# A change to a kernel

A Trainium2 kernel in raw Bass. Each change is traced through the code before it is run; then its result is given, and at the end why.

## The inputs

From the reference program:

~~~python
kernel_name = 'mk_seq_postln_d1_jaxref_r4_20a0b9'
_drawn_inputs = setup_inputs
def setup_inputs(seed: int=0):
    np.random.seed(seed)
    _w = jnp.asarray
    def _L0_attn_setup():
        import jax, jax.numpy as jnp
        import numpy as np
        HIDDEN = 512
        KEY = 512
        EPS = 1e-05
        key = jax.random.key(seed)
        k1, k2, k3 = jax.random.split(key, 3)
        B, S = (4, 512)
        x = jax.random.normal(k1, (B, S, HIDDEN), dtype=jnp.float32)
        bq = 1.0 / np.sqrt(HIDDEN)
        qkv = jax.random.uniform(k2, (HIDDEN, KEY * 3), minval=-bq, maxval=bq, dtype=jnp.float32)
        bo = 1.0 / np.sqrt(KEY)
        o_proj = jax.random.uniform(k3, (KEY, HIDDEN), minval=-bo, maxval=bo, dtype=jnp.float32)
        gamma = jnp.ones((HIDDEN,), dtype=jnp.float32)
        beta = jnp.zeros((HIDDEN,), dtype=jnp.float32)
        return {'x': x, 'qkv': qkv, 'o_proj': o_proj, 'gamma': gamma, 'beta': beta}
    _L0_attn_in = _L0_attn_setup()
    def _L0_ffn_setup():
        import jax, jax.numpy as jnp
        import numpy as np
        TOP_K = 2
        key = jax.random.key(seed)
        ks = jax.random.split(key, 5)
        B, S, D, INTER, E = (4, 512, 512, 512, 8)
        x = jax.random.normal(ks[0], (B, S, D), dtype=jnp.float32)
        w1 = jax.random.normal(ks[1], (INTER, D), dtype=jnp.float32) * (1.0 / np.sqrt(D))
        w3 = jax.random.normal(ks[2], (INTER, INTER), dtype=jnp.float32) * (1.0 / np.sqrt(INTER))
        w2 = jax.random.normal(ks[3], (D, INTER), dtype=jnp.float32) * (1.0 / np.sqrt(INTER))
        wr = jax.random.normal(ks[4], (E, D), dtype=jnp.float32) * (1.0 / np.sqrt(D))
        return {'x': x, 'w1': w1, 'w3': w3, 'w2': w2, 'wr': wr}
    _L0_ffn_in = _L0_ffn_setup()
    _d = {'L0_attn_x': _L0_attn_in['x'], 'L0_attn_qkv': _L0_attn_in['qkv'], 'L0_attn_o_proj': _L0_attn_in['o_proj'], 'L0_attn_gamma': _L0_attn_in['gamma'], 'L0_attn_beta': _L0_attn_in['beta'], 'L0_ffn_w1': _L0_ffn_in['w1'], 'L0_ffn_w3': _L0_ffn_in['w3'], 'L0_ffn_w2': _L0_ffn_in['w2'], 'L0_ffn_wr': _L0_ffn_in['wr']}
    _x0 = _d['L0_attn_x']
    _d['L0_attn_x'] = jax.random.normal(jax.random.fold_in(jax.random.key(seed), 1), (4, 2048, 512), dtype=_x0.dtype)
    del _x0
    return _d
def setup_inputs(seed=0):
    import zlib
    import numpy as np
    out = dict(_drawn_inputs(seed))
    spreads = {'L0_attn_gamma': (1.0, 0.6), 'L0_attn_beta': (0.0, 0.504)}
    factors = {'L0_attn_qkv': 3.067, 'L0_attn_o_proj': 2.912, 'L0_ffn_w1': 8.0, 'L0_ffn_wr': 8.0}
    for name, (base, spread) in spreads.items():
        noise = np.random.default_rng([zlib.crc32(name.encode()), seed]).standard_normal(out[name].shape)
        drawn = base * np.exp(spread * noise) if base else spread * noise
        out[name] = jnp.asarray(drawn.astype(out[name].dtype))
    for name, factor in factors.items():
        out[name] = (out[name] * factor).astype(out[name].dtype)
    return out
~~~

## The kernel

This version passes the check below. Parts that the changes do not touch are left out, as marked.

~~~python
from contextlib import ExitStack
import concourse.bass as bass
from concourse import mybir
from concourse.alu_op_type import AluOpType as ALU
F32 = mybir.dt.float32
F32R = mybir.dt.float32r
BF16 = mybir.dt.bfloat16
U32 = mybir.dt.uint32
ACT = mybir.ActivationFunctionType
AX = mybir.AxisListType
P = 128
D = 512
DC = D // P
EPS = 1e-5
MASKED = -3.0e38
E = 8
TOP_K = 2
DMA = 16
def attention_mlp(nc, x, wq_t, wk_t, wv_t, wo, gamma, beta, w1_t, w3_t, w2_t, wr_t, out):
    B, S = 4, x.shape[0] // 4
    TILES = S // P
    GROUP = 4
    GROUPS = TILES // GROUP
    SCALE = float(D) ** -0.5
# ... lines 25 to 28 left out
    SLOTS = 3
    def uses(slot, tiles=TILES):
        return len(range(slot, tiles, SLOTS))
    BEFORE = [sum(chunks(u) for u in range(t)) for t in range(TILES + 1)]
    CHUNKS = BEFORE[TILES]
    x1_scratch = nc.dram_tensor("x1_scratch", [B * S, D], F32, kind="Internal").ap()
    with ExitStack() as whole:
        def sb(name, shape, dt=F32, ctx=whole):
            return ctx.enter_context(nc.sbuf_tensor(name, shape, dt))
        def sem(name):
            return whole.enter_context(nc.semaphore(name))
        psum = whole.enter_context(nc.psum_tensor("psum", [P, 8, 512], F32))
# ... lines 41 to 45 left out
        gamma_sb = sb("gamma_sb", [P, DC])
        beta_sb = sb("beta_sb", [P, DC])
        stage01 = ExitStack()
        whole.enter_context(stage01)
        m_hi = sb("m_hi", [P, DC, D], F32R)
        m_lo = sb("m_lo", [P, DC, D], F32R)
        wvo_hi = sb("wvo_hi", [P, DC, D], F32R)
        wvo_lo = sb("wvo_lo", [P, DC, D], F32R)
        w1_hi, w1_lo, w3_hi, w3_lo = m_hi, m_lo, wvo_hi, wvo_lo
        xin = sb("xin", [P, 2, D])
        stats = sb("stats", [P, 2, 6])
# ... lines 57 to 76 stand in the diff
        rowmax4 = sb("rowmax4", [P, 4], F32, stage01)
        rowmax = sb("rowmax", [P, 1], F32, stage01)
        bias = sb("bias", [P, 2], F32, stage01)
# ... lines 80 to 85 stand in the diff
        XBANK = 7
        consts_memset = sem("consts_memset")
        consts_ready = sem("consts_ready")
        half_ready = sem("half_ready")
        affine_loaded = sem("affine_loaded")
        weights_loaded = [sem(f"weights_loaded{i}") for i in range(4)]
        weights_hi = sem("weights_hi")
        weights_split = sem("weights_split")
        fold_done = sem("fold_done")
        fold_hi = sem("fold_hi")
        fold_split = sem("fold_split")
# ... lines 97 to 102 stand in the diff
        g_hi_ready = sem("g_hi_ready")
        g_ready = sem("g_ready")
# ... lines 105 to 107 left out
        scores_ready = sem("scores_ready")
        bias_ready = sem("bias_ready")
        probs_ready = sem("probs_ready")
        probs_turned = sem("probs_turned")
        pt_hi_ready = sem("pt_hi_ready")
        pt_ready = sem("pt_ready")
        pv_done = sem("pv_done")
        res_loaded = [sem(f"res_loaded{i}") for i in range(SLOTS)]
# ... lines 116 to 118 left out
        x1_stored = [sem(f"x1_stored{i}") for i in range(SLOTS)]
        out_ready = sem("out_ready")
        out_stored = sem("out_stored")
# ... lines 122 to 126 left out
        XUNITS = 4
# ... lines 128 to 134 left out
        stage2 = ExitStack()
        whole.enter_context(stage2)
        x1_in = sb("x1_in", [P, 2, GROUP, D], F32, stage2)
        x1t_hi = sb("x1t_hi", [P, DC, GROUP * P], F32R, stage2)
        x1t_lo = sb("x1t_lo", [P, DC, GROUP * P], F32R, stage2)
        h1_hi = sb("h1_hi", [P, DC, GROUP * P], F32R, stage2)
# ... lines 141 to 150 stand in the diff
        lmax = sb("lmax", [P, GROUP], F32, stage2)
        shifted = sb("shifted", [P, GROUP, E], F32, stage2)
# ... lines 153 to 160 stand in the diff
        best_at_f = sb("best_at_f", [P, GROUP, 8], F32, stage2)
        chosen = sb("chosen", [P, TOP_K, GROUP, E], F32, stage2)
        picked = sb("picked", [P, GROUP, E], F32, stage2)
        kept = sb("kept", [P, GROUP, E], F32, stage2)
# ... lines 165 to 168 left out
        acc_sb = sb("acc_sb", [P, D], F32, stage2)
# ... lines 170 to 176 left out
        LOGIT = 4
        LOGIT_T = 5
        ACC = 7
        FINAL = 6
        fold_memset = sem("fold_memset")
# ... lines 182 to 194 left out
        x1t_hi_ready = sem("x1t_hi_ready")
        x1t_ready = sem("x1t_ready")
        h1_product = sem("h1_product")
        h1_hi_ready = sem("h1_hi_ready")
        h1_ready = sem("h1_ready")
        h2_product = sem("h2_product")
        h2_hi_ready = sem("h2_hi_ready")
        h2_ready = sem("h2_ready")
        logits_product = sem("logits_product")
        logits_copied = sem("logits_copied")
        logits_turned = sem("logits_turned")
# ... lines 206 to 212 left out
        acc_turned = sem("acc_turned")
# ... lines 214 to 216 left out
        rows_variance = sem("rows_variance")
# ... lines 218 to 223 stand in the diff
            o = psum[:, bank, 0:n]
            pe.matmul(o, ws, ms, start=first, stop=False, skip_group_check=True)
# ... lines 226 to 232 stand in the diff
            for s in start_at_one:
                sp.sem_inc(s, 1)
            for i, w in enumerate((wq_t, wk_t, wv_t, wo)):
                sp.dma_start(raw[i][:], w.rearrange("(c p) n -> p c n", p=P)).then_inc(weights_loaded[i], DMA)
                if i == 1:
                    sp.dma_start(gamma_sb[:], gamma).then_inc(affine_loaded, DMA)
                    sp.dma_start(beta_sb[:], beta).then_inc(affine_loaded, DMA)
            with sp.Fori(0, B) as b:
                def store_x1(t):
                    sp.wait_ge(x1_ready, b * TILES + t + 1)
                    sp.dma_start(x1_scratch[bass.ds(b * S + t * P, P), :], tok[:, t % SLOTS, :]).then_inc(x1_stored[t % SLOTS], DMA)
                def store_out(t):
                    sp.wait_ge(out_ready, b * TILES + t + 1)
                    sp.dma_start(out[bass.ds(b * S + t * P, P), :], outb[:]).then_inc(out_stored, DMA)
# ... lines 247 to 273 left out
        def _(pool):
# ... lines 275 to 278 left out
            for m in (ident, ident_bf):
                pool.affine_select(out=m[:], in_=m[:], compare_op=ALU.not_equal, fill=1.0, base=0,
                                   pattern=[[-1, P]], channel_multiplier=1).then_inc(consts_ready, 1)
            pool.affine_select(out=mask_bf[:], in_=mask_bf[:], compare_op=ALU.is_ge, fill=MASKED, base=0,
                               pattern=[[-1, P]], channel_multiplier=1).then_inc(consts_ready, 1)
            pool.memset(minus_half[:], -0.5).then_inc(half_ready, 1)
            pool.wait_ge(half_ready, 1)
            def inverse_root(b, n, a=0, z=2):
                pool.wait_ge(variance_ready, FIRST_NORMS + b * NORMS + n)
                pool.tensor_tensor(rstd[:, a:z], var_eps[:, a:z], minus_half[:, 0:z - a], ALU.pow).then_inc(rstd_ready, 1)
            def batch(b, last):
                n = 0
                for t in range(TILES):
                    if t % GROUP == 1 and t < TILES - GROUP:
                        n += 1
                        inverse_root(b, n)
# ... lines 295 to 307 stand in the diff
                inverse_root(0, n + 1 - FIRST_NORMS)
# ... lines 309 to 321 stand in the diff
            pool.memset(euler[:], 2.718281828459045).then_inc(euler_ready, 1)
# ... lines 323 to 326 left out
            pool.wait_ge(rows_variance, 1)
# ... lines 328 to 348 stand in the diff
                    if n // 2 + 1 < TILES // 2:
                        load_x(b, n // 2 + 1)
                    else:
# ... lines 352 to 363 stand in the diff
                    act.activation(g_hi[:, j, :], psum[:, j, :], ACT.Copy).then_inc(g_hi_ready, 1)
            def project_v(b, g):
                for j in range(GROUP):
                    act.wait_ge(v_projected, b * TILES + GROUP * g + j + 1)
                    act.activation(v_hi[:, GROUP * g + j, :], psum[:, turn_bank(v_use(g, j)), :], ACT.Copy).then_inc(v_hi_ready, 1)
            def exp(b, t, c):
                if c == 0:
                    act.wait_ge(bias_ready, b * TILES + t + 1)
                if t:
                    act.wait_ge(probs_turned, 1 + b * CHUNKS + min(BEFORE[t - 1] + c + 1, BEFORE[t]))
                w = width(t, c)
                act.activation(probs[:, 512 * c:512 * c + w], psum[:, c, 0:w], ACT.Exp, bias=bias[:, t % 2:t % 2 + 1],
                               scale=SCALE, accum_out=sums4[:, t % 2, c:c + 1]).then_inc(probs_ready, 1)
            def exp_first(b):
# ... lines 378 to 380 left out
                act.activation(probs[:, 0:w], psum[:, 0, 0:w], ACT.Exp, bias=bias[:, 0:1],
                               scale=SCALE, accum_out=sums4[:, 0, 0:1]).then_inc(probs_ready, 1)
# ... lines 383 to 396 left out
            def batch(b, last):
                for t in range(TILES):
# ... lines 399 to 438 left out
                    if last and t == TILES - 2:
                        act.wait_ge(scores_ready, B * CHUNKS)
                        for i in range(SLOTS):
                            act.wait_ge(x1_stored[i], 1 + uses(i, 2 * GROUP) * DMA)
                        for i in range(2):
# ... lines 444 to 451 stand in the diff
            with act.Fori(0, B - 1) as b:
                batch(b, False)
            batch(B - 1, True)
            def turn_x1(i, c):
                act.wait_ge(x1_turned, i * DC + c + 1)
                act.activation(x1t_hi[:, c, :], psum[:, c, :], ACT.Copy).then_inc(x1t_hi_ready, 1)
            def silu(bank, n, hi, done):
# ... lines 459 to 464 stand in the diff
                        act.wait_ge(h2_ready, 1 + i * 4)
# ... lines 466 to 473 stand in the diff
                for n in range(GROUP):
# ... lines 475 to 478 left out
                    if n < 2:
                        act.wait_ge(h1_ready, i * 4 + 3 + n)
# ... lines 481 to 490 left out
            act.activation(acc_sb[:], psum[:, ACC, :], ACT.Copy).then_inc(acc_copied, 1)
            for c in range(DC):
                act.wait_ge(acc_turned, c + 1)
                act.activation(acc_t[:, c, :], psum[:, c, 0:P], ACT.Copy).then_inc(acc_t_ready, 1)
        @block.vector
# ... lines 496 to 509 stand in the diff
            at_batch = [0]
# ... lines 511 to 528 left out
            def norm_x(b, pair):
                for s in range(2):
                    dve.wait_ge(x_loaded[s], b * (TILES // 2 * DMA) + (pair + 1) * DMA)
# ... lines 532 to 534 left out
                normalised(1, xin[:, 1, :], xin[:, 1, :]).then_inc(x_normed, 1)
# ... lines 536 to 544 stand in the diff
                    dve.tensor_tensor(g_lo[:, j, :], psum[:, j, :], g_hi[:, j, :], ALU.subtract).then_inc(g_ready, 1)
            def split_v(b, g, tiles=(0, GROUP)):
                for j in range(*tiles):
                    dve.wait_ge(v_hi_ready, b * TILES + GROUP * g + j + 1)
                    dve.tensor_tensor(v_lo[:, GROUP * g + j, :], psum[:, turn_bank(v_use(g, j)), :],
                                      v_hi[:, GROUP * g + j, :], ALU.subtract).then_inc(v_ready, 1)
            def split_probs(b, t, c):
                n, w = BEFORE[t] + c, width(t, c)
                dve.wait_ge(pt_hi_ready, b * CHUNKS + n + 1)
                dve.tensor_tensor(pt_lo[:, n % 2, 0:w], psum[:, turn_bank(turn_use(t, c)), 0:w],
                                  pt_hi[:, n % 2, 0:w], ALU.subtract).then_inc(pt_ready, 1)
            def chunk_max(b, t, c):
                dve.wait_ge(scores_ready, b * CHUNKS + BEFORE[t] + c + 1)
# ... lines 558 to 567 left out
            def residual(b, t):
                dve.wait_ge(pv_done, 1 + b * CHUNKS + BEFORE[t + 1])
                dve.wait_ge(res_doubled, b * TILES + t + 1)
                y = tok[:, t % SLOTS, :]
                dve.scalar_tensor_tensor(out=y, in0=psum[:, ATTN, :], scalar=rinv[:, t % 2:t % 2 + 1], in1=y,
                                         op0=ALU.mult, op1=ALU.add).then_inc(attn_read, 1)
            def behind_statistics(b, t):
                if t < TILES:
                    dve.wait_ge(attn_read, 1 + b * TILES + t + 1)
                if t:
                    dve.wait_ge(x1_ready, b * TILES + t)
                statistics(0 if t < TILES else 1, 2 if t else 1, lambda s: tok[:, (t - s) % SLOTS, :])
            def behind_apply(b, t):
                roots()
                if t < TILES:
                    y = tok[:, t % SLOTS, :]
                    normalised(0, y, y).then_inc(x1_ready, 1)
                if t:
                    dve.wait_ge(out_stored, 1 + b * (TILES * DMA) + (t - 1) * DMA)
                    normalised(1, outb[:], tok[:, (t - 1) % SLOTS, :]).then_inc(out_ready, 1)
# ... lines 588 to 592 left out
            def batch(b, last):
                at_batch[0] = b
                count[0], norms[0] = FIRST_OWN, FIRST_NORMS
                for t in range(TILES):
# ... lines 597 to 625 left out
                    if t:
                        behind_apply(b, t - 1)
                    if chunks(t) > 2:
# ... lines 629 to 634 stand in the diff
                        split_x(b, g + 1, 3)
                        split_g(b, g + 1)
                        split_v(b, g + 1)
                    if more and k == 0:
                        split_x(b, g + 1, 1)
                    if k == 3 and g + 2 < GROUPS:
                        norm_x(b, 2 * (g + 2))
                    if k == 3 and g + 2 == GROUPS and not last:
                        norm_x(b + 1, 0)
                    if t == TILES - 2 and not last:
                        norm_x(b + 1, 1)
# ... lines 646 to 684 stand in the diff
            split_v(0, 0)
            assert count[0] == FIRST_OWN and norms[0] == FIRST_NORMS
            with dve.Fori(0, B - 1) as b:
                batch(b, False)
            batch(B - 1, True)
            dve.wait_ge(iota_ready, 1)
            ROUTE = 14
            def group(i, last):
# ... lines 693 to 697 left out
                def spread(a):
                    return a.unsqueeze(2).to_broadcast([P, GROUP, E])
                def split_x1(c):
                    dve.wait_ge(x1t_hi_ready, (i + 1) * DC + c + 1)
                    dve.tensor_tensor(x1t_lo[:, c, :], psum[:, c, :], x1t_hi[:, c, :], ALU.subtract).then_inc(x1t_ready, 1)
# ... lines 703 to 718 stand in the diff
                mine(dve.tensor_tensor(route[:], expo[:], spread(erec[:]), ALU.mult))
# ... lines 720 to 724 left out
                for t in range(GROUP):
                    at = dve.max_index(best_at[:, t, :], best[:, t, :], route[:, t, :])
# ... lines 727 to 749 left out
            dve.wait_ge(rows_loaded, DMA)
            dve.wait_ge(rows_product, 1)
            done = NG * ROUTE
            dve.tensor_tensor(rows[:], rows[:], psum[0:E, FINAL, :], ALU.add).then_inc(rown, 1)
# ... lines 754 to 759 left out
            dve.wait_ge(rows_rstd, 1)
# ... lines 761 to 782 stand in the diff
                        at = 256 * k + P * tile
# ... lines 784 to 795 stand in the diff
            def project_v(b, g):
                for j in range(GROUP):
                    tile = GROUP * g + j
                    free_turn_bank(b, v_use(g, j))
                    at = slice(tile * P, (tile + 1) * P)
# ... lines 801 to 804 left out
            def free_turn_bank(b, n):
                n -= 2
                if n < 0:
                    pe.wait_ge(pt_ready, 1 + b * CHUNKS)
                    return
                for g in range(GROUPS):
                    if v_use(g, 0) <= n <= v_use(g, GROUP - 1):
                        pe.wait_ge(v_ready, b * TILES + GROUP * g + n - v_use(g, 0) + 1)
                        return
# ... lines 814 to 826 stand in the diff
                        pe.matmul(psum[:, c, w - P:w], ident_bf[:], mask_bf[:], start=False, stop=False, skip_group_check=True)
                last.then_inc(scores_ready, 1)
            def turn_probs(b, t, c):
                n = turn_use(t, c)
                pe.wait_ge(probs_ready, 1 + b * CHUNKS + BEFORE[t] + c + 1)
# ... lines 832 to 835 left out
                last.then_inc(probs_turned, 1)
            def attend(b, t, c):
# ... lines 838 to 844 left out
                for k in range(blocks):
                    at = slice(k * P, (k + 1) * P)
# ... lines 847 to 850 left out
            def batch(b, last):
                for t in range(TILES):
# ... lines 853 to 882 left out
                    if more and k == 0:
                        turn_x(b, g + 1, 1)
                    if more and k == 2:
                        project_g(b, g + 1)
# ... lines 887 to 894 stand in the diff
            with pe.Fori(0, B - 1) as b:
                batch(b, False)
            batch(B - 1, True)
            def turn_x1(i, c):
                for t in range(GROUP):
                    last = pe.transpose(psum[:, c, t * P:(t + 1) * P], slot_of(i)[:, t, c * P:(c + 1) * P], ident[:])
# ... lines 901 to 904 left out
            def gate(i, n, before=False):
                if n == 0:
                    pe.wait_ge(gates_ready, 2 * i + 2)
                pe.wait_ge(h2_ready, 1 + i * 4 + (0 if before else n + 1))
# ... lines 909 to 917 stand in the diff
                    for c in range(DC):
                        last = split_product(pe, n, w1_hi[:, c, cols], w1_lo[:, c, cols], x1t_hi[:, c, :], x1t_lo[:, c, :], c == 0, c == DC - 1)
# ... lines 920 to 947 stand in the diff
                        for c in (2, 3):
# ... lines 949 to 952 left out
            pe.wait_ge(x1_loaded[0], DMA)
            pe.wait_ge(probs_ready, 1 + B * CHUNKS)
# ... lines 955 to 966 left out
            def loads(i, parity_):
                return (NG // 2) * DMA
# ... lines 969 to 971 left out
            pe.drain().then_inc(acc_done, 1)
# ... lines 973 to 979 stand in the diff
                last = pe.matmul(psum[:, FINAL, :], acc_t[:, c, :], w2_sb[:, c, :], start=(c == 0), stop=(c == DC - 1))
# ... lines 981 to 1007 left out
~~~

## The check

Each version is built for the chip and then run in the instruction-level simulator with its race detector on. The run must end, and the outputs must be finite and agree with the reference within bounds. A version can fail by a data race, a semaphore race, a deadlock, NaN or inf, wrong values, a read of memory that it has not written, or a refusal by the build. The simulator fills memory that was never written with NaN and refuses most reads of bytes that still belong to an earlier tile.

## Change 1, to the kernel above

~~~diff
--- before.py
+++ after.py
@@ -57,20 +57,8 @@
         meanvar = sb("meanvar", [P, 2, 2])
         var_eps = sb("var_eps", [P, 2])
         rstd = sb("rstd", [P, 2])
-        setup = ExitStack()
-        raw = [sb(f"raw{i}", [P, DC, D], F32, setup) for i in range(4)]
-        raw_hi = [sb(f"raw_hi{i}", [P, DC, D], F32R, setup) for i in range(4)]
-        raw_lo = [sb(f"raw_lo{i}", [P, DC, D], F32R, setup) for i in range(4)]
-        setup.close()
         xt_hi = sb("xt_hi", [P, DC, S], F32R, stage01)
         xt_lo = sb("xt_lo", [P, DC, S], F32R, stage01)
-        v_hi = sb("v_hi", [P, TILES, D], F32R, stage01)
-        v_lo = sb("v_lo", [P, TILES, D], F32R, stage01)
-        g_hi = sb("g_hi", [P, DC, GROUP * P], F32R, stage01)
-        g_lo = sb("g_lo", [P, DC, GROUP * P], F32R, stage01)
-        probs = sb("probs", [P, S], F32, stage01)
-        pt_hi = sb("pt_hi", [P, 2, GROUP * P], F32R, stage01)
-        pt_lo = sb("pt_lo", [P, 2, GROUP * P], F32R, stage01)
         affine = sb("affine", [P, 512], F32, stage01)
         tok = sb("tok", [P, SLOTS, D], F32, stage01)
         outb = sb("outb", [P, D], F32, stage01)
@@ -80,6 +68,18 @@
         sums4 = sb("sums4", [P, 2, 4], F32, stage01)
         rowsum = sb("rowsum", [P, 1], F32, stage01)
         rinv = sb("rinv", [P, 2], F32, stage01)
+        setup = ExitStack()
+        raw = [sb(f"raw{i}", [P, DC, D], F32, setup) for i in range(4)]
+        raw_hi = [sb(f"raw_hi{i}", [P, DC, D], F32R, setup) for i in range(4)]
+        raw_lo = [sb(f"raw_lo{i}", [P, DC, D], F32R, setup) for i in range(4)]
+        setup.close()
+        v_hi = sb("v_hi", [P, TILES, D], F32R, stage01)
+        v_lo = sb("v_lo", [P, TILES, D], F32R, stage01)
+        g_hi = sb("g_hi", [P, DC, GROUP * P], F32R, stage01)
+        g_lo = sb("g_lo", [P, DC, GROUP * P], F32R, stage01)
+        probs = sb("probs", [P, S], F32, stage01)
+        pt_hi = sb("pt_hi", [P, 2, GROUP * P], F32R, stage01)
+        pt_lo = sb("pt_lo", [P, 2, GROUP * P], F32R, stage01)
         stage01.close()
         TURN0 = 4
         ATTN = 6
@@ -97,6 +97,7 @@
         x_loaded = [sem(f"x_loaded{i}") for i in range(2)]
         x_normed = sem("x_normed")
         x_turned = sem("x_turned")
+        affine_ready = sem("affine_ready")
         xt_hi_ready = sem("xt_hi_ready")
         xt_ready = sem("xt_ready")
         g_projected = sem("g_projected")
@@ -141,10 +142,14 @@
         h1_lo = sb("h1_lo", [P, DC, GROUP * P], F32R, stage2)
         wr_s = sb("wr_s", [P, DC, P], F32R, stage2)
         gates_s = sb("gates_s", [P, GROUP, P], F32R, stage2)
+        h2_hi = sb("h2_hi", [P, 2, D], F32R, stage2)
+        h2_lo = sb("h2_lo", [P, 2, D], F32R, stage2)
+        wr_raw = sb("wr_raw", [P, DC, E], F32, stage2)
+        taken = 2 * GROUP * D + 4 * DC * GROUP * P + DC * P + GROUP * P + 4 * D + DC * E
+        sb("not_yet_free", [P, 2 * DC * S - taken + (2 + SLOTS) * D + 64], F32, stage2)
         act_f = sb("act_f", [P, 2, D], F32, stage2)
         logits_t = sb("logits_t", [P, GROUP * P], F32, stage2)
-        wr_raw = sb("wr_raw", [P, DC, E], F32, stage2)
-        fold = sb("fold", [P, P], F32, stage2)
+        fold_rows = sb("fold_rows", [P, P], F32, stage2)
         expert_f = sb("expert_f", [P, GROUP, E], F32, stage2)
         euler = sb("euler", [P, GROUP, E], F32, stage2)
         logits = sb("logits", [P, GROUP, E], F32, stage2)
@@ -153,8 +158,6 @@
         expo = sb("expo", [P, GROUP, E], F32, stage2)
         esum = sb("esum", [P, GROUP], F32, stage2)
         erec = sb("erec", [P, GROUP], F32, stage2)
-        h2_hi = sb("h2_hi", [P, 2, D], F32R, stage2)
-        h2_lo = sb("h2_lo", [P, 2, D], F32R, stage2)
         route = sb("route", [P, GROUP, E], F32, stage2)
         best = sb("best", [P, GROUP, 8], F32, stage2)
         best_at = sb("best_at", [P, GROUP, 8], U32, stage2)
@@ -218,6 +221,8 @@
         rows_rstd = sem("rows_rstd")
         rows_ready = sem("rows_ready")
         rows_stored = sem("rows_stored")
+        def fold_bank(n):
+            return n if n < 7 else 0
         def h2_bank(n):
             return (n + 2) % 4
         def split_product(pe, bank, ws, w_lo, ms, m_lo_, first, last, n=512):
@@ -226,7 +231,7 @@
             pe.matmul(o, w_lo, ms, start=False, stop=False, skip_group_check=True)
             return pe.matmul(o, ws, m_lo_, start=False, stop=last, skip_group_check=True)
         block = whole.enter_context(nc.Block())
-        start_at_one = [*x1_stored, out_stored, xt_ready, xt_hi_ready, probs_turned, pv_done, probs_ready, pt_ready,
+        start_at_one = [*x1_stored, out_stored, xt_ready, affine_ready, probs_turned, pv_done, probs_ready, pt_ready,
                         attn_read, h2_ready, h1_hi_ready, h2_hi_ready, logits_copied]
         @block.sync
         def _(sp):
@@ -295,13 +300,16 @@
                     if t:
                         n += 1
                         inverse_root(b, n, 0, 2 if t > 1 else 1)
-                    if (t % GROUP == 3 and t < TILES - 1 and not (last and t > TILES - 2 * GROUP)) or (t >= TILES - 2 and not last):
+                    if (t % GROUP == 3 and t < TILES - 1 and not (last and t > TILES - 2 * GROUP)) or (t == TILES - 2 and not last):
                         n += 1
                         inverse_root(b, n)
                     slot = t % SLOTS
                     pool.wait_ge(res_loaded[slot], b * (uses(slot) * DMA) + (t // SLOTS + 1) * DMA)
                     pool.tensor_tensor(tok[:, slot, :], tok[:, slot, :], tok[:, slot, :], ALU.add).then_inc(res_doubled, 1)
                 inverse_root(b, n + 1)
+                if not last:
+                    n += 1
+                    inverse_root(b, n + 1)
                 inverse_root(b, n + 2, 1, 2)
                 assert last or n + 2 == NORMS
             for n in range(FIRST_NORMS):
@@ -309,13 +317,13 @@
             with pool.Fori(0, B - 1) as b:
                 batch(b, False)
             batch(B - 1, True)
-            pool.wait_ge(scores_ready, B * CHUNKS)
-            pool.memset(fold[:], 0.0).then_inc(fold_memset, 1)
+            pool.wait_ge(pv_done, 1 + B * CHUNKS)
+            pool.memset(fold_rows[:], 0.0).then_inc(fold_memset, 1)
             pool.wait_ge(fold_memset, 1)
-            pool.affine_select(out=fold[:], in_=fold[:], compare_op=ALU.not_equal, fill=1.0, base=0,
+            pool.affine_select(out=fold_rows[:], in_=fold_rows[:], compare_op=ALU.not_equal, fill=1.0, base=0,
                                pattern=[[-1, P]], channel_multiplier=1).then_inc(fold_memset, 1)
             pool.wait_ge(fold_memset, 2)
-            pool.affine_select(out=fold[:], in_=fold[:], compare_op=ALU.not_equal, fill=1.0, base=-E,
+            pool.affine_select(out=fold_rows[:], in_=fold_rows[:], compare_op=ALU.not_equal, fill=1.0, base=-E,
                                pattern=[[-1, P]], channel_multiplier=1).then_inc(fold_ready, 1)
             pool.iota(expert_f[:], pattern=[[0, GROUP], [1, E]], base=0, channel_multiplier=0,
                       allow_small_or_imprecise_dtypes=True).then_inc(iota_ready, 1)
@@ -328,21 +336,20 @@
             pool.tensor_tensor(rrstd[:], rvar_eps[:], minus_half[0:E, 0:1], ALU.pow).then_inc(rows_rstd, 1)
         @block.scalar
         def _(act):
-            for i in range(4):
-                act.wait_ge(weights_loaded[i], DMA)
+            def weights_to_hi(pair):
                 for c in range(DC):
-                    act.activation(raw_hi[i][:, c, :], raw[i][:, c, :], ACT.Copy).then_inc(weights_hi, 1)
-            for n in range(2 * DC):
-                hi = m_hi if n < DC else wvo_hi
-                act.wait_ge(fold_done, n + 1)
-                act.activation(hi[:, n % DC, :], psum[:, n, :], ACT.Copy).then_inc(fold_hi, 1)
-            act.wait_ge(affine_loaded, 2 * DMA)
+                    for i in (2 * pair, 2 * pair + 1):
+                        act.wait_ge(weights_loaded[i], DMA)
+                        act.activation(raw_hi[i][:, c, :], raw[i][:, c, :], ACT.Copy).then_inc(weights_hi, 1)
+            def fold_to_hi(pair):
+                for n in range(pair * DC, (pair + 1) * DC):
+                    act.wait_ge(fold_done, n + 1)
+                    act.activation((m_hi, wvo_hi)[pair][:, n % DC, :], psum[:, fold_bank(n), :], ACT.Copy).then_inc(fold_hi, 1)
             def load_x(b, pair):
                 for slot in range(2):
                     act.dma_start(xin[:, slot, :], x[bass.ds(b * S + (2 * pair + slot) * P, P), :]).then_inc(x_loaded[slot], DMA)
             def turn_x(b, g, u, more=True):
                 n = g * XUNITS + u
-                at = (GROUP * g + 2 * (u // 2)) * P
                 act.wait_ge(xt_ready, 1 + b * (GROUPS * XUNITS) + n)
                 act.wait_ge(x_turned, b * (GROUPS * XUNITS) + n + 1)
                 if u % 2 == 1 and more:
@@ -352,12 +359,9 @@
                         load_x(b + 1, 0)
                 for k in range(2):
                     c = 2 * (u % 2) + k
-                    src = psum[:, XBANK, 256 * k:256 * (k + 1)]
-                    act.activation(affine[:, 256 * k:256 * (k + 1)], src, ACT.Identity,
-                                   bias=beta_sb[:, c:c + 1], scale=gamma_sb[:, c:c + 1])
-                    last = act.activation(xt_hi[:, c, at:at + 256], src, ACT.Identity,
-                                          bias=beta_sb[:, c:c + 1], scale=gamma_sb[:, c:c + 1])
-                last.then_inc(xt_hi_ready, 1)
+                    last = act.activation(affine[:, 256 * k:256 * (k + 1)], psum[:, XBANK, 256 * k:256 * (k + 1)],
+                                          ACT.Identity, bias=beta_sb[:, c:c + 1], scale=gamma_sb[:, c:c + 1])
+                last.then_inc(affine_ready, 1)
             def project_g(b, g):
                 for j in range(DC):
                     act.wait_ge(g_projected, b * (GROUPS * DC) + g * DC + j + 1)
@@ -444,8 +448,15 @@
                             act.dma_start(x1_in[:, i], x1_scratch[i * 512:(i + 1) * 512, :].rearrange("(t p) d -> p t d", p=P)).then_inc(x1_loaded[i], DMA)
                         act.dma_start(wr_raw[:], wr_t.rearrange("(c p) n -> p c n", p=P)).then_inc(wr_loaded, DMA)
             load_x(0, 0)
-            for u in range(XUNITS):
-                turn_x(0, 0, u)
+            weights_to_hi(0)
+            act.wait_ge(affine_loaded, 2 * DMA)
+            turn_x(0, 0, 0)
+            turn_x(0, 0, 1)
+            weights_to_hi(1)
+            fold_to_hi(0)
+            turn_x(0, 0, 2)
+            turn_x(0, 0, 3)
+            fold_to_hi(1)
             project_g(0, 0)
             exp(0, 0, 0)
             project_v(0, 0)
@@ -459,6 +470,8 @@
                 act.activation(act_f[:, n % 2, :], psum[:, bank, :], ACT.Silu)
                 act.activation(hi, psum[:, bank, :], ACT.Silu).then_inc(done, 1)
             def group(i, last):
+                act.wait_ge(logits_product, i + 1)
+                act.activation(logits_t[:], psum[:, LOGIT, :], ACT.Copy).then_inc(logits_copied, 1)
                 for n in range(DC):
                     act.wait_ge(h1_product, i * 4 + n + 1)
                     if n < 2:
@@ -466,8 +479,6 @@
                     else:
                         act.wait_ge(h1_ready, i * 4 + n - 1)
                     silu(n, n, h1_hi[:, n, :], h1_hi_ready)
-                act.wait_ge(logits_product, i + 1)
-                act.activation(logits_t[:], psum[:, LOGIT, :], ACT.Copy).then_inc(logits_copied, 1)
                 if not last:
                     turn_x1(i + 1, 0)
                     turn_x1(i + 1, 1)
@@ -496,14 +507,17 @@
         def _(dve):
             def carry_wait():
                 dve.memset(unused[:], 0.0)
-            for i in range(4):
+            def weights_to_lo(pair):
                 for c in range(DC):
-                    dve.wait_ge(weights_hi, i * DC + c + 1)
-                    dve.tensor_tensor(raw_lo[i][:, c, :], raw[i][:, c, :], raw_hi[i][:, c, :], ALU.subtract).then_inc(weights_split, 1)
-            for n in range(2 * DC):
-                hi, lo = (m_hi, m_lo) if n < DC else (wvo_hi, wvo_lo)
-                dve.wait_ge(fold_hi, n + 1)
-                dve.tensor_tensor(lo[:, n % DC, :], psum[:, n, :], hi[:, n % DC, :], ALU.subtract).then_inc(fold_split, 1)
+                    for k in range(2):
+                        i = 2 * pair + k
+                        dve.wait_ge(weights_hi, pair * 2 * DC + 2 * c + k + 1)
+                        dve.tensor_tensor(raw_lo[i][:, c, :], raw[i][:, c, :], raw_hi[i][:, c, :], ALU.subtract).then_inc(weights_split, 1)
+            def fold_to_lo(pair):
+                hi, lo = ((m_hi, m_lo), (wvo_hi, wvo_lo))[pair]
+                for n in range(pair * DC, (pair + 1) * DC):
+                    dve.wait_ge(fold_hi, n + 1)
+                    dve.tensor_tensor(lo[:, n % DC, :], psum[:, fold_bank(n), :], hi[:, n % DC, :], ALU.subtract).then_inc(fold_split, 1)
             FIRST_OWN = 2 * FIRST_NORMS + 1
             OWN = 2 * NORMS + TILES * 3 + (TILES - GROUP)
             count, norms = [0], [0]
@@ -536,9 +550,13 @@
             def split_x(b, g, u):
                 at = (GROUP * g + 2 * (u // 2)) * P
                 c = 2 * (u % 2)
-                dve.wait_ge(xt_hi_ready, 1 + b * (GROUPS * XUNITS) + g * XUNITS + u + 1)
-                dve.tensor_tensor(xt_lo[:, c:c + 2, at:at + 256], affine[:].rearrange("p (k n) -> p k n", k=2),
-                                  xt_hi[:, c:c + 2, at:at + 256], ALU.subtract).then_inc(xt_ready, 1)
+                n = b * (GROUPS * XUNITS) + g * XUNITS + u + 1
+                value = affine[:].rearrange("p (k n) -> p k n", k=2)
+                dve.wait_ge(affine_ready, 1 + n)
+                dve.tensor_copy(xt_hi[:, c:c + 2, at:at + 256], value).then_inc(xt_hi_ready, 1)
+                dve.wait_ge(xt_hi_ready, n)
+                dve.tensor_tensor(xt_lo[:, c:c + 2, at:at + 256], value, xt_hi[:, c:c + 2, at:at + 256],
+                                  ALU.subtract).then_inc(xt_ready, 1)
             def split_g(b, g):
                 for j in range(DC):
                     dve.wait_ge(g_hi_ready, b * (GROUPS * DC) + g * DC + j + 1)
@@ -629,6 +647,8 @@
                         split_probs(b, t, 2)
                     if t == TILES - 1 and not last:
                         split_g(b + 1, 0)
+                    if t == TILES - 1 and last:
+                        start_stage2()
                     if chunks(t) > 3:
                         split_probs(b, t, 3)
                     if more and k == 2:
@@ -646,39 +666,50 @@
                     first = TILES - 1 - GROUP
                     if last and first <= t < TILES - 1:
                         split_w13(2 * (t - first))
-                if not last:
+                if last:
+                    residual(b, TILES - 1)
+                    split_first_x1()
+                    behind_statistics(b, TILES - 1)
+                    behind_apply(b, TILES - 1)
+                else:
                     row_bias(b + 1, 0)
-                    split_v(b + 1, 0, (0, 2))
+                    residual(b, TILES - 1)
+                    behind_statistics(b, TILES - 1)
+                    split_v(b + 1, 0, (0, 1))
+                    behind_apply(b, TILES - 1)
+                    split_v(b + 1, 0, (1, 2))
                     norm_x(b + 1, 2)
-                residual(b, TILES - 1)
-                if last:
-                    start_stage2()
-                else:
-                    split_v(b + 1, 0, (2, GROUP))
-                behind_statistics(b, TILES - 1)
-                behind_apply(b, TILES - 1)
+                    split_v(b + 1, 0, (2, 3))
                 behind_statistics(b, TILES)
                 behind_apply(b, TILES)
+                if not last:
+                    split_v(b + 1, 0, (3, 4))
                 assert last or (count[0] == FIRST_OWN + OWN and norms[0] == FIRST_NORMS + NORMS)
             def start_stage2():
+                dve.wait_ge(scores_ready, B * CHUNKS)
                 dve.memset(wr_s[:].bitcast(F32), 0.0).then_inc(zeros_ready, 1)
                 dve.memset(gates_s[:].bitcast(F32), 0.0).then_inc(zeros_ready, 1)
                 dve.memset(h2_hi[:].bitcast(F32), 0.0).then_inc(zeros_ready, 1)
                 dve.memset(h2_lo[:].bitcast(F32), 0.0).then_inc(zeros_ready, 1)
                 dve.wait_ge(zeros_ready, 4)
-                for c in range(DC):
-                    dve.wait_ge(x1t_hi_ready, c + 1)
-                    dve.tensor_tensor(x1t_lo[:, c, :], psum[:, c, :], x1t_hi[:, c, :], ALU.subtract).then_inc(x1t_ready, 1)
                 dve.wait_ge(wr_loaded, DMA)
                 dve.tensor_copy(wr_s[:, :, 0:E], wr_raw[:]).then_inc(wr_hi, 1)
                 dve.wait_ge(wr_hi, 1)
                 dve.tensor_tensor(wr_s[:, :, E:2 * E], wr_raw[:], wr_s[:, :, 0:E], ALU.subtract).then_inc(wr_split, 1)
+            def split_first_x1():
+                for c in range(DC):
+                    dve.wait_ge(x1t_hi_ready, c + 1)
+                    dve.tensor_tensor(x1t_lo[:, c, :], psum[:, c, :], x1t_hi[:, c, :], ALU.subtract).then_inc(x1t_ready, 1)
             norm_x(0, 0)
+            weights_to_lo(0)
             split_x(0, 0, 0)
             split_x(0, 0, 1)
+            weights_to_lo(1)
             norm_x(0, 1)
+            fold_to_lo(0)
             split_x(0, 0, 2)
             split_x(0, 0, 3)
+            fold_to_lo(1)
             split_g(0, 0)
             row_bias(0, 0)
             norm_x(0, 2)
@@ -703,16 +734,19 @@
                 def split_h2(n):
                     dve.wait_ge(h2_hi_ready, 1 + i * 4 + n + 1)
                     dve.tensor_tensor(h2_lo[:, n % 2, :], act_f[:, n % 2, :], h2_hi[:, n % 2, :], ALU.subtract).then_inc(h2_ready, 1)
-                for n in range(DC):
+                def split_h1(n):
                     dve.wait_ge(h1_hi_ready, 1 + i * 4 + n + 1)
                     dve.tensor_tensor(h1_lo[:, n, :], act_f[:, n % 2, :], h1_hi[:, n, :], ALU.subtract).then_inc(h1_ready, 1)
-                if not last:
-                    split_x1(0)
-                    split_x1(1)
+                split_h1(0)
                 dve.wait_ge(logits_turned, i + 1)
                 mine(dve.tensor_copy(logits[:], psum[:, LOGIT_T, 0:GROUP * E].rearrange("p (t e) -> p t e", e=E)))
                 mine(dve.tensor_reduce(lmax[:], logits[:], AX.X, ALU.max))
                 dve.tensor_tensor(shifted[:], logits[:], spread(lmax[:]), ALU.subtract).then_inc(logits_shifted, 1)
+                for n in range(1, DC):
+                    split_h1(n)
+                if not last:
+                    split_x1(0)
+                    split_x1(1)
                 dve.wait_ge(exp_ready, i + 1)
                 mine(dve.tensor_reduce(esum[:], expo[:], AX.X, ALU.add))
                 mine(dve.reciprocal(erec[:], esum[:]))
@@ -761,22 +795,21 @@
             dve.tensor_scalar(rows_out[:], rows[:], rmeanvar[:, 0:1], rrstd[:], ALU.subtract, ALU.mult).then_inc(rows_ready, 1)
         @block.tensor
         def _(pe):
-            for n in range(2 * DC):
-                a, w = (0, 1) if n < DC else (2, 3)
-                if n % DC == 0:
-                    pe.wait_ge(weights_split, (w + 1) * DC)
-                rows_at = slice(n % DC * P, (n % DC + 1) * P)
-                for c in range(DC):
-                    last = split_product(pe, n, raw_hi[a][:, c, rows_at], raw_lo[a][:, c, rows_at],
-                                         raw_hi[w][:, c, :], raw_lo[w][:, c, :], c == 0, c == DC - 1)
-                last.then_inc(fold_done, 1)
-            pe.wait_ge(fold_split, 2 * DC)
-            pe.wait_ge(consts_ready, 3)
+            def fold_weights(pair, chunks_):
+                a, w = 2 * pair, 2 * pair + 1
+                for c in chunks_:
+                    pe.wait_ge(weights_split, pair * 2 * DC + 2 * c + 2)
+                    for n in range(DC):
+                        rows_at = slice(n * P, (n + 1) * P)
+                        last = split_product(pe, fold_bank(pair * DC + n), raw_hi[a][:, c, rows_at], raw_lo[a][:, c, rows_at],
+                                             raw_hi[w][:, c, :], raw_lo[w][:, c, :], c == 0, c == DC - 1)
+                        if c == DC - 1:
+                            last.then_inc(fold_done, 1)
             def turn_x(b, g, u):
                 n = g * XUNITS + u
                 if u % 2 == 0:
                     pe.wait_ge(x_normed, b * (TILES // 2) + n // 2 + 1)
-                pe.wait_ge(xt_hi_ready, 1 + b * (GROUPS * XUNITS) + n)
+                pe.wait_ge(affine_ready, 1 + b * (GROUPS * XUNITS) + n)
                 for k in range(2):
                     c = 2 * (u % 2) + k
                     for tile in range(2):
@@ -784,12 +817,13 @@
                         last = pe.transpose(psum[:, XBANK, at:at + P], xin[:, tile, c * P:(c + 1) * P], ident[:])
                 last.then_inc(x_turned, 1)
             def project_g(b, g):
-                pe.wait_ge(xt_ready, 1 + b * (GROUPS * XUNITS) + (g + 1) * XUNITS)
                 pe.wait_ge(probs_ready, 1 + b * CHUNKS + BEFORE[GROUP * g])
                 at = slice(GROUP * g * P, GROUP * (g + 1) * P)
                 for j in range(DC):
                     cols = slice(j * P, (j + 1) * P)
                     for c in range(DC):
+                        if j == 0 and c % 2 == 0:
+                            pe.wait_ge(xt_ready, 1 + b * (GROUPS * XUNITS) + g * XUNITS + 3 + c // 2)
                         last = split_product(pe, j, m_hi[:, c, cols], m_lo[:, c, cols],
                                              xt_hi[:, c, at], xt_lo[:, c, at], c == 0, c == DC - 1)
                     last.then_inc(g_projected, 1)
@@ -814,13 +848,13 @@
                 before = sum(GROUP for g in range(GROUPS) if v_use(g, 0) < n)
                 pe.wait_ge(pt_ready, 1 + b * CHUNKS + n - before + 1)
             def score(b, t, c):
-                if c == 0:
-                    pe.wait_ge(g_ready, b * (GROUPS * DC) + (t // GROUP + 1) * DC)
                 pe.wait_ge(probs_ready, 1 + b * CHUNKS + (min(BEFORE[t - 1] + c + 1, BEFORE[t]) if t else 0))
                 w = width(t, c)
                 q = slice(t % GROUP * P, (t % GROUP + 1) * P)
                 keys = slice(512 * c, 512 * c + w)
                 for k in range(DC):
+                    if c == 0 and t % GROUP == 0:
+                        pe.wait_ge(g_ready, b * (GROUPS * DC) + (t // GROUP) * DC + k + 1)
                     last = split_product(pe, c, g_hi[:, k, q], g_lo[:, k, q], xt_hi[:, k, keys], xt_lo[:, k, keys],
                                          k == 0, k == DC - 1, w)
                     if k == 0 and c == chunks(t) - 1:
@@ -887,8 +921,16 @@
                         project_v(b, g + 1)
                 if not last:
                     project_v(b + 1, 0)
-            for u in range(XUNITS):
-                turn_x(0, 0, u)
+            pe.wait_ge(consts_ready, 3)
+            turn_x(0, 0, 0)
+            turn_x(0, 0, 1)
+            fold_weights(0, range(DC))
+            turn_x(0, 0, 2)
+            pe.wait_ge(fold_split, 1)
+            fold_weights(1, range(2))
+            turn_x(0, 0, 3)
+            fold_weights(1, range(2, DC))
+            pe.wait_ge(fold_split, 2 * DC)
             project_g(0, 0)
             score(0, 0, 0)
             project_v(0, 0)
@@ -909,9 +951,13 @@
                 pe.matmul(psum[:, ACC, :], gates_s[:, n, :], h2_hi[:, n % 2, :], start=False, stop=False, skip_group_check=True)
                 pe.matmul(psum[:, ACC, :], gates_s[:, n, :], h2_lo[:, n % 2, :], start=False, stop=False, skip_group_check=True).then_inc(gated, 1)
             def group(i, last_group, parity):
+                pe.wait_ge(logits_copied, 1 + i)
+                for c in range(DC):
+                    pe.wait_ge(x1t_ready, i * DC + c + 1)
+                    pe.matmul(psum[:, LOGIT, :], wr_s[:, c, :], x1t_hi[:, c, :], start=(c == 0), stop=False)
+                    last = pe.matmul(psum[:, LOGIT, :], wr_s[:, c, :], x1t_lo[:, c, :], start=False, stop=(c == DC - 1))
+                last.then_inc(logits_product, 1)
                 for n in range(DC):
-                    if n == 0:
-                        pe.wait_ge(x1t_ready, (i + 1) * DC)
                     if n < 2:
                         pe.wait_ge(h2_hi_ready, 1 + i * 4 - 1 + n)
                     cols = slice(n * P, (n + 1) * P)
@@ -920,28 +966,25 @@
                     last.then_inc(h1_product, 1)
                     if n == 0:
                         gate(i, 3, before=True)
-                pe.wait_ge(logits_copied, 1 + i)
-                for c in range(DC):
-                    pe.matmul(psum[:, LOGIT, :], wr_s[:, c, :], x1t_hi[:, c, :], start=(c == 0), stop=False)
-                    last = pe.matmul(psum[:, LOGIT, :], wr_s[:, c, :], x1t_lo[:, c, :], start=False, stop=(c == DC - 1))
-                last.then_inc(logits_product, 1)
+                        pe.wait_ge(logits_copied, 1 + i + 1)
+                        for t in range(GROUP):
+                            last = pe.matmul(psum[:, LOGIT_T, t * E:(t + 1) * E], logits_t[:, t * P:(t + 1) * P], fold_rows[:, 0:E], start=True, stop=True)
+                        last.then_inc(logits_turned, 1)
                 if not last_group:
                     slot[0] = 1 - parity
                     pe.wait_ge(x1_loaded[slot[0]], loads(i, parity))
                     for c in range(2):
                         pe.wait_ge(h1_hi_ready, 1 + i * 4 + c + 1)
                         turn_x1(i + 1, c)
-                pe.wait_ge(logits_copied, 1 + i + 1)
-                for t in range(GROUP):
-                    last = pe.matmul(psum[:, LOGIT_T, t * E:(t + 1) * E], logits_t[:, t * P:(t + 1) * P], fold[:, 0:E], start=True, stop=True)
-                last.then_inc(logits_turned, 1)
                 for n in range(GROUP):
                     if n == 0:
-                        pe.wait_ge(h1_ready, (i + 1) * 4)
+                        pe.wait_ge(h1_hi_ready, 1 + i * 4 + 3)
                     if n == 2 and not last_group:
                         pe.wait_ge(x1t_ready, (i + 1) * DC + 2)
                     at = slice(n * P, (n + 1) * P)
                     for c in range(DC):
+                        if n == 0:
+                            pe.wait_ge(h1_ready, i * 4 + c + 1)
                         last = split_product(pe, h2_bank(n), h1_hi[:, c, at], h1_lo[:, c, at], w3_hi[:, c, :], w3_lo[:, c, :], c == 0, c == DC - 1)
                     last.then_inc(h2_product, 1)
                     if n == 2 and not last_group:
@@ -973,7 +1016,7 @@
             pe.wait_ge(acc_copied, 1)
             pe.wait_ge(h2_hi_ready, 1 + NG * 4)
             for c in range(DC):
-                pe.matmul(psum[:, c, 0:P], acc_sb[:, c * P:(c + 1) * P], fold[:], start=True, stop=True).then_inc(acc_turned, 1)
+                pe.matmul(psum[:, c, 0:P], acc_sb[:, c * P:(c + 1) * P], fold_rows[:], start=True, stop=True).then_inc(acc_turned, 1)
             pe.wait_ge(w2_loaded, DMA)
             for c in range(DC):
                 pe.wait_ge(acc_t_ready, c + 1)
~~~

### Trace

1. Hunks in order.
 - `raw*`/`setup` move to sit over `v_hi ... pt_lo` instead of over `xt_hi, xt_lo, v_hi`.
 - New semaphore `affine_ready`, which replaces `xt_hi_ready` in `start_at_one`.
 - Stage 2: `h2_*` and `wr_raw` move up, filler `not_yet_free` is added, `fold` becomes `fold_rows`.
 - `fold_bank(n)` sends fold 7 to bank 0.
 - Pool: one `inverse_root` moves behind the loop; the `fold_rows` memset waits on `pv_done`.
 - ACT: weights and folds are split in pairs; `turn_x` writes only `affine`; logits copy comes first in `group`.
 - DVE: paired splits, `xt_hi` written by DVE, batch tail and `start_stage2` reordered, routing head moved after `split_h1(0)`.
 - PE: `fold_weights` interleaved with `turn_x`; finer waits in `project_g`, `score`, `group`.

2. Setup overlay. Raw tensors: 12 x 8 KiB = 96 KiB. The tensors after them: 32+32+8+8+8+4+4 = 96 KiB, so the peak does not grow. `xt_*`, `affine`, `tok` are now disjoint from raw, which the early `turn_x` needs. Can `g_hi` be written over `raw_lo0` while the fold reads it? ACT writes `g_hi` after `g_projected`, a matmul behind every fold matmul; the Trainium skill's TensorE page says matmuls complete in program order. The same chain covers `v_hi`, `probs` and `pt_*`. Closed.

3. Weights counters. ACT order is c, then the two tensors: values 8*pair+2c+k+1, which is the DVE wait. PE waits `pair*8 + 2c + 2`: 2,4,6,8, then 10,...,16. Right. `fold_done` rises only at c=3: n=0..3 give 1..4, pair 1 gives 5..8. Each n has its own bank (0-3; 4,5,6,0), with `turn_x` in bank 7, so no `start` clears another open group. Bank 0 reuse: `pe.wait_ge(fold_split, 1)` follows both the ACT and DVE reads of fold 0. `project_g(0,0)` waits `fold_split` 8.

4. Does the prologue lock?
 - PE: turn0, turn1, fold0, turn2, wait split 1, half fold1, turn3, rest.
 - ACT: hi0, turn0, turn1, hi1, foldhi0, turn2, turn3, foldhi1.
 - DVE: norm0, lo0, split0, split1, lo1, norm1, foldlo0, split2, split3, foldlo1.
 PE turn1 needs `affine_ready` 2 (SP's one plus ACT turn0). ACT turn1 needs `xt_ready` 2, from split0 after lo0, fed by hi0. PE turn2 needs norm1, after lo1 (hi1 is behind ACT turn1) and the load issued in turn1. Split 1 needs foldhi0, which needs fold0, done. PE turn3 needs `affine_ready` 4, from ACT turn2. ACT turn3 needs `xt_ready` 4: split2, behind foldlo0. No cycle.

5. `affine` and `xt_hi`. PE waits `affine_ready` 1+n before rewriting bank 7; ACT waits `xt_ready` 1+n before rewriting `affine`; DVE waits 1+(units+1), which SP's increment cannot satisfy alone. `xt_hi_ready` starts at 0 and has only DVE increments; wait n after increment n orders copy and subtract. The operand shapes are both [P,2,256], SBUF to SBUF, and the copy to F32R is the form already used for `wr_s`. Could `xt_hi` of batch b+1 overwrite keys still read? The chain PE scores, `x_turned`, ACT, `affine_ready`, DVE orders it as far as printed lines show. Any left-out wait on `xt_hi_ready` is not visible.

6. `project_g`: c=0 waits units 0,1,2, which hold c 0,1 of both tile pairs; c=2 waits all four. Right. `score`: for t%4=0, chunk 0, k waits `g_ready` ...+k+1; k=0 also frees bank 0. Later tiles are behind k=3 on the same queue.

7. Pool norms, not last. DVE tail: statistics(15), `norm_x(b+1,2)`, statistics(16). Pool: with N after the loop, N+1, then n=N+1 gives N+2, then N+3 on lane 1 only. Same order, and lane 1 matches `statistics(1, ...)`. Doubling of tile 15 precedes the first of these, as `residual(15)` needs. Last batch: N+1, N+2. Right.

8. Tail on DVE. `residual(15)` now precedes all `split_v(b+1,0)`. PE issues `project_v(b+1,0)` as the last act of its batch, after tile 15's products, so `pv_done` does not need a `v_ready` of the next batch. Tile 2 needs tile 0's split and tile 3 tile 1's; neither `behind_apply` waits on those. The x pair for `norm_x(b+1,2)` was loaded by unit 3's turn, before `split_g(b+1,0)`. Closed.

9. Stage 2 layout. Bytes: 16384 + 4*8192 + 2048 + 2048 + 8192 + 128 = 61568, inside the 65536 of `xt_hi`/`xt_lo`. Elements 15392 equals `taken`. Filler: 16384-15392+2560+64 = 3616, covering `affine`, `tok`, `outb` (2560) and 64 for 18 elements of small tensors. Then `act_f` starts around `v_hi`. If padding pushed it onto `rinv`, ACT's write still follows `h1_product`, `x1t_ready` and hence `residual(15)`. Do the early memsets hit live bytes? `start_stage2` waits `scores_ready` B*CHUNKS, the last xt reads; targets all lie under 64 KiB. `fold_rows`, `expert_f`, `euler` lie over `v_hi` and wait `pv_done` 1+B*CHUNKS. The loads of the later tensors are in left-out lines.

10. `start_stage2` at t=15: `wr_loaded` comes from ACT's t=14 DMA, which needs only scores. `split_first_x1` follows `residual(15)`, hence all products; its PE and ACT partners need the x1 load and probs, not later DVE work.

11. `group`. PE logits wait `logits_copied` 1+i (bank 4 copied) and `x1t_ready` i*4+c+1; the fourth wait covers h1. The wait for `wr_split` is in no printed line, though the old `group` held none either, so it lies outside. LOGIT_T waits `logits_copied` 2+i. Bank 5's previous reading precedes `gates_ready`, which PE awaited in the former group. `logits_t` is rewritten only after `logits_product`(i+1), behind its reads.
 Cycle? DVE stops at `logits_turned` after `split_h1(0)`; ACT has silu 0, 1, and 2 (needs `h1_ready` i*4+1). PE reaches LOGIT_T after h1 n=0 and the old gate, which need only the former group's h2. Then `split_h1(1)` frees silu 3. Open.
 h2 n=0 uses bank 2: `h1_hi_ready` 1+i*4+3 frees it. n=1 uses bank 3: `h1_ready` i*4+4 at c=3 implies silu 3 read it. n=2 uses bank 0 behind `x1t_ready` (i+1)*4+2. For i=0 and the last group the same numbers hold.

12. Weighing: no fault follows from the printed lines. The riskiest new access is the memset of `h2_lo` during tile 15, closed by `dve.wait_ge(scores_ready, B * CHUNKS)` and the 61568-byte total; next is bank 0's second fold, closed by `pe.wait_ge(fold_split, 1)`. What remains is left-out waits on `xt_hi_ready`, `wr_split` and late loads. The forecast is a pass.

Verdict before the run: it passes the check (chance of passing: 83 in 100).

### Result

The version passed the check.

## Why change 1 passed

A near version failed with a data race:

~~~text
RaceCondition: Single-core race (core 0)
WRITE(act_f) without proper synchronization with prior op READ(outb) that updates out_stored to 1025, but this WRITE only waited on out_stored >= 993. The prior op is SDMA packets on HWDGE queue of SP (qSPDynamicHW) engines 0,1,2,3,4,5,6,7,8,9,10,11,12,13,14,15 (#197 on engine 0).
[cut]
~~~

From that version to this one:

~~~diff
--- before.py
+++ after.py
@@ -146,5 +146,6 @@
         h2_lo = sb("h2_lo", [P, 2, D], F32R, stage2)
         wr_raw = sb("wr_raw", [P, DC, E], F32, stage2)
-        behind = sb("behind", [P, 5 * D + 64], F32, stage2)
+        taken = 2 * GROUP * D + 4 * DC * GROUP * P + DC * P + GROUP * P + 4 * D + DC * E
+        sb("not_yet_free", [P, 2 * DC * S - taken + (2 + SLOTS) * D + 64], F32, stage2)
         act_f = sb("act_f", [P, 2, D], F32, stage2)
         logits_t = sb("logits_t", [P, GROUP * P], F32, stage2)
~~~

The risk lay in where `act_f` starts. `xt_hi` and `xt_lo` hold 2 * 4 * 2048 = 16384 elements per partition; `affine`, `tok` and `outb` follow at 16384, 16896 and 18432, and `outb` ends at 18944. Stage 2 tensors before the filler take 15392. The line `2 * DC * S - taken + (2 + SLOTS) * D + 64` gives 3616, so `act_f` starts at 19008, beyond `outb`.

The near version's `behind` had 5 * 512 + 64 = 2624 elements and left out the 992 still unused under `xt_lo`. `act_f` then spanned 18016 to 19040, over all of `outb` and the end of `tok`. The message names that pair: WRITE(act_f) against SP's store reading `outb`, which takes `out_stored` to 1 + 64 * 16 = 1025, while the write had waited for 993.

In the new tail `split_first_x1()` precedes both closing `behind_apply` calls. The first group's logits and h1 products can therefore run, and `silu` can write `act_f`, before the last output row is stored; likely this is `silu` 0 or 1, since `silu` 2 waits for `h1_ready`. The deciding rule is from the code and the message: nothing orders `silu` behind that store, so the bytes must differ.

On a chip. No chip run of this version is shown, and a pass in the simulator leaves that open.

The trace in hindsight. The forecast was right. Step 9 decided it: 61568 bytes, 15392 elements and a filler of 3616 all recount. Step 10 is false where it says the t=14 DMA "needs only scores": ACT also waits `x1_stored[i]` for `1 + uses(i, 2 * GROUP) * DMA`, which is 49, 49 and 33, met long before. Step 11 is false where it says the same numbers hold for the last group: there `if n == 2 and not last_group` skips the `x1t_ready` wait, and bank 0 is free because the `h1_ready` waits at n=0 already follow `silu` 0's reads. Step 12 ranked the `h2_lo` memset and bank 0 as riskiest; the near run shows `act_f` over `outb` broke. Steps 5, 9, 11 and 12 left waits on `xt_hi_ready`, `wr_split` and the late loads to unprinted lines; the pass settles those for the simulator.

To carry over. When a stage's tensors are laid over an earlier stage's and its start is moved earlier, add up both layouts from the common base and check that each early-written tensor shares no bytes with any buffer whose store may still be in flight, unless its write waits for that store.
